# A change to a kernel

A Trainium2 kernel in raw Bass. Each change is traced through the code before it is run; then its result is given, and at the end why.

## The inputs

From the reference program:

~~~python
kernel_name = 'mk_adaln_d1_jaxref_r8_19fe72'
~~~

The reference program's inputs, by name, type and shape:

~~~text
L0_attn_x: float32 [8, 512, 256]
L0_attn_Wq: float32 [2048, 256]
L0_attn_Wk: float32 [512, 256]
L0_attn_Wv: float32 [512, 256]
L0_attn_Wo: float32 [256, 2048]
L0_ffn_gate_w: float32 [15, 256]
L0_ffn_w1: float32 [15, 176, 256]
L0_ffn_w2: float32 [15, 256, 176]
L0_ffn_w3: float32 [15, 176, 256]
L0_ffn_sw1: float32 [176, 256]
L0_ffn_sw2: float32 [256, 176]
L0_ffn_sw3: float32 [176, 256]
L0_c: float32 [8, 256]
L0_wmod: float32 [256, 1536]
~~~

## The kernel

This version passes the check below. Parts that the changes do not touch are left out, as marked.

~~~python
import math
from contextlib import ExitStack
import concourse.bass as bass
from concourse import mybir
def adaln_moe_kernel(nc, x, c_t, wmod, wqkv_t, wo_t, gate_t, w13_t, w2_t, rope, tabc, tokc, out):
    fp32, f16, bf16, u32 = mybir.dt.float32, mybir.dt.float16, mybir.dt.bfloat16, mybir.dt.uint32
    ALU, ACT, AX = mybir.AluOpType, mybir.ActivationFunctionType, mybir.AxisListType
    B, S, D = x.shape
    TT = S // 128
    KK = D // 128
    HD = 128
    NKV = 4
    NH = 16
    GRP = NH // NKV
# ... lines 15 to 17 left out
    E = gate_t.shape[1]
# ... lines 19 to 21 left out
    T = B * S
    W = D + 4
# ... lines 24 to 29 left out
    NT = NSH + NRT
    RSLOTS = 4
    STAGES = 4
    UNR = 8
    WSCALE = 16.0
    PSCALE = 1024.0
    SCALE = 1.0 / math.sqrt(HD)
    EPS = 1e-5
# ... lines 38 to 44 stand in the diff
            return stack.enter_context(nc.sbuf_tensor(name, shape, dt))
        def sem(name):
            return ctx.enter_context(nc.semaphore(name))
# ... lines 48 to 54 stand in the diff
        wqkv_hi = sb("wqkv_hi", [128, KK, NPROJ], f16, p1)
        wqkv_lo = sb("wqkv_lo", [128, KK, NPROJ], f16, p1)
# ... lines 57 to 59 left out
        rows_a = sb("rows_a", [128, 2, D], fp32, p1)
        hm_a = sb("hm_a", [128, TT, D], fp32, p1)
# ... lines 62 to 69 stand in the diff
        wo_lo = sb("wo_lo", [128, NH, D], f16, p1)
        hT_hi = sb("hT_hi", [128, KK, S], f16, p1)
        hT_lo = sb("hT_lo", [128, KK, S], f16, p1)
        gate_f = sb("gate_f", [128, KK, E], fp32, p1)
        gate_hi = sb("gate_hi", [128, KK, E], f16, p1)
        gate_lo = sb("gate_lo", [128, KK, E], f16, p1)
# ... lines 76 to 79 left out
        ones = sb("ones", [128, 128], f16, p1)
        upper = sb("upper", [128, 128], f16, p1)
# ... lines 82 to 90 left out
        rinv = sb("rinv", [128, GRP, TT], fp32, p1)
# ... lines 92 to 97 left out
        hot16 = sb("hot16", [128, TT, E], f16, p1)
        posa = sb("posa", [128, 3, TT, E], fp32, p1)
# ... lines 100 to 105 left out
        hm_b = sb("hm_b", [128, TT, W], fp32, p1)
        idxs = sb("idxs", [128, 2, TT], u32, p1)
        p1.close()
        p2 = ExitStack()
# ... lines 110 to 126 left out
        xT_hi = sb("xT_hi", [128, 2, KK, 128], f16, p2)
        xT_lo = sb("xT_lo", [128, 2, KK, 128], f16, p2)
        sg = sb("sg", [128, 2, INTER], fp32, p2)
        second = sb("second", [128, UNR], fp32, p2)
        goal = sb("goal", [128, UNR], u32, p2)
        gain = sb("gain", [128, UNR], fp32, p2)
# ... lines 133 to 138 stand in the diff
        yo = sb("yo", [128, 2, TT, D], fp32, p3)
        p3.close()
        wst = [pr[:, :, :].rearrange("p a b -> p (a b)")[:, 6 * D:6 * D + NPROJ],
# ... lines 142 to 149 left out
        ps = ctx.enter_context(nc.psum_tensor("ps", [128, 8, 512], fp32))
        mscr = nc.dram_tensor("mod_rows", (B, 6 * D), fp32, kind="Internal").ap()
        hd = nc.dram_tensor("expert_in", (NE * REG, W), fp32, kind="Internal").ap()
# ... lines 153 to 156 left out
        small_loaded = sem("small_loaded")
        consts_set = sem("consts_set")
        weights_hi_set, weights_lo_set = sem("weights_hi_set"), sem("weights_lo_set")
# ... lines 160 to 162 left out
        rows_b_loaded = sem("rows_b_loaded")
# ... lines 164 to 167 left out
        ln2_scaled, ln2_done = sem("ln2_scaled"), sem("ln2_done")
# ... lines 169 to 171 left out
        v_lo_set = sem("v_lo_set")
# ... lines 173 to 175 left out
        qk_hi_set = sem("qk_hi_set")
        qk_lo_set = sem("qk_lo_set")
# ... lines 178 to 185 stand in the diff
        x_updated = sem("x_updated")
        logits_ready, route_step = sem("logits_ready"), sem("route_step")
        logits_exp = sem("logits_exp")
        counts_ready, dest_rows_ready = sem("counts_ready"), sem("dest_rows_ready")
        running_counts = sem("running_counts")
        dest_step = sem("dest_step")
        row_scattered, shared_rows_stored = sem("row_scattered"), sem("shared_rows_stored")
# ... lines 193 to 214 left out
        choices_added, sum_gated = sem("choices_added"), sem("sum_gated")
        output_ready = sem("output_ready")
# ... lines 217 to 223 stand in the diff
        ROUTE = 8
        PIECE = NE * INTER
        P2 = [(w13_hi[:, k, h * PIECE:(h + 1) * PIECE], w13_lo[:, k, h * PIECE:(h + 1) * PIECE], 128, PIECE)
              for k in range(KK) for h in range(2)]
        P2 += [(w2_hi[:, m, h * 2048:(h + 1) * 2048], w2_lo[:, m, h * 2048:(h + 1) * 2048], HI, 2048)
# ... lines 229 to 241 stand in the diff
        hsh = hd[SH0:SH0 + T, 0:D].rearrange("(t p) d -> p t d", p=128)
        by_choice = yd.rearrange("(k t p) d -> p k t d", k=2, p=128)
        block = ctx.enter_context(nc.Block())
        def stages(u, r, routed=None):
# ... lines 246 to 274 left out
        def _(sp):
            sp.sem_inc(shared_rows_stored, 16)
# ... lines 277 to 279 left out
            sp.dma_start(xs[:, 0:TT, :], xd[:, 0:TT, :]).then_inc(x0_loaded, 16)
            for k in range(KK):
# ... lines 282 to 288 stand in the diff
            sp.wait_ge(mod_step, MODSTEPS)
            sp.dma_start(mscr[:, :], mrow).then_inc(mod_stored, 16)
            sp.wait_ge(mod_stored, 16)
            def mod_rows(dst, b, a, n, done):
                sp.dma_start(dst, mscr[bass.ds(b, 1), a * D:(a + n) * D].to_broadcast([128, n * D])).then_inc(done, 16)
            ra, rb = (t[:, :, :].rearrange("p a b -> p (a b)") for t in (rows_a, rows_b))
            mod_rows(ra, 0, 0, 2, rows_a_loaded)
            mod_rows(rb, 0, 2, 3, rows_b_loaded)
            sp.wait_ge(weights_lo_set, NPIECE)
# ... lines 298 to 312 stand in the diff
                    w2_t[(n - 2 * KK) // 2, :, (n % 2) * w:(n % 2 + 1) * w]
                sp.dma_start(stage[0:p, n % STAGES, 0:w], src).then_inc(piece_loaded[n % STAGES], 16)
            sp.wait_ge(qk_lo_set, B * NQK + RSLOTS)
# ... lines 316 to 327 stand in the diff
                stage_piece(n)
            sp.wait_ge(shared_rows_stored, 16 * (B + 1))
            sp.wait_ge(table_step, TABSTEPS)
            def load(j, r, w):
                at = sp.value_load(tab_r[0:1, bass.ds(j, 1)], min_val=0, max_val=PAD0)
                sp.dma_start(xt[:, r, 0:w], hd[bass.ds(at, 128), 0:w]).then_inc(tile_loaded[r], 16)
            for r in range(UNR):
                load(r, r, D)
            sp.dma_start(gates[:, :, :], mscr[:, 5 * D:6 * D].unsqueeze(0).to_broadcast([128, B, D])).then_inc(gates_loaded, 16)
# ... lines 337 to 358 left out
        def _(pool):
# ... lines 360 to 388 left out
            def modulate_rest(b):
                pool.wait_ge(ln2_scaled, b + 1)
                pool.wait_ge(shared_rows_stored, b * 16 + 16)
                pool.wait_ge(batch_sent, b + 1)
                nc.gpsimd.tensor_tensor(hm_b[:, :, 0:D], hc[:, :, :], rows_b[:, 1:2, :].to_broadcast([128, TT, D]),
                                        ALU.add).then_inc(ln2_done, 1)
            def rope_tile(b, n, r):
                pool.wait_ge(qk_swapped, n + (b * NQK + 1))
                pool.wait_ge(qk_rotated, n + (b * NQK + 1))
                nc.gpsimd.tensor_tensor(rt2[:, r, :], qsw[:, r, :], ropes[:, 1, :], ALU.mult).then_inc(sin_product, 1)
# ... lines 399 to 406 left out
            def normalise(b, h, slot):
                for q, i in enumerate(STRIPS):
                    w = 128 * (i + 1)
# ... lines 410 to 416 stand in the diff
                    nc.gpsimd.indirect_dma_start(
                        out=hd[:, :], out_offset=bass.IndirectOffsetOnAxis(ap=idxs[:, k, i:i + 1], axis=0),
                        in_=hm_b[:, i, :], in_offset=None).then_inc(row_scattered, 16)
            def begin_scatter(b):
                pool.wait_ge(dest_rows_ready, b + 1)
                pool.wait_ge(ln2_done, b + 1)
# ... lines 423 to 469 left out
            with pool.Fori(0, NE) as e:
                at = pool.value_load(runu[0:1, bass.ds(e, 1)], min_val=0, max_val=PAD0)
                pool.dma_start(hd[bass.ds(at, 128), :], zrow[:, :]).then_inc(pads_stored, 16)
            with pool.Fori(0, NRT // UNR) as u:
                for r in range(UNR):
                    pool.wait_ge(result_evacuated, u * UNR + (NSH + r + 1 + SLOTS))
                    pool.wait_ge(send_begun, u * UNR + (r + 1))
                    pool_carrier().then_inc(send_begun, 1)
                    nc.gpsimd.indirect_dma_start(
                        out=yd[:, :], out_offset=bass.IndirectOffsetOnAxis(ap=goal[:, r:r + 1], axis=0),
                        in_=ys[:, r, :], in_offset=None, bounds_check=2 * T - 1,
                        oob_is_err=False).then_inc(result_sent[r], 16)
            for b in range(B):
                pool.wait_ge(results_loaded[b % 4], 32 * (b // 4 + 1))
                nc.gpsimd.tensor_tensor(yk[:, b % 4, 0, :, :], yk[:, b % 4, 0, :, :], yk[:, b % 4, 1, :, :],
# ... lines 485 to 491 stand in the diff
            for k in range(KK):
                for a, b, f in SPANS:
                    nc.scalar.activation(wqkv_hi[:, k, a:b], wst[k][:, a:b], ACT.Copy,
                                         scale=f).then_inc(weights_hi_set, 1)
            act.wait_ge(wo_loaded, 16)
            nc.scalar.activation(wo_hi[:, :, :].rearrange("p a b -> p (a b)"), wo_st, ACT.Copy,
                                 scale=WSCALE).then_inc(weights_hi_set, 1)
            act.wait_ge(small_loaded, 64)
            nc.scalar.activation(gate_hi[:, :, :], gate_f[:, :, :], ACT.Copy, scale=WSCALE).then_inc(weights_hi_set, 1)
            def transposed_hi(n, bank):
                for k in range(KK):
                    act.wait_ge(rows_transposed, n * KK + (k + 1))
                    nc.scalar.copy(hT_hi[:, k, :], ps[:, bank + k, :]).then_inc(rows_t_hi, 1)
            def swap(b, n, bank, slot):
# ... lines 506 to 508 left out
                nc.scalar.copy(qsw[64:128, slot, :], ps[0:64, bank, :]).then_inc(qk_swapped, 1)
            def rot_hi(b, n, slot):
                act.wait_ge(qk_rotated, n + (b * NQK + 1 + SLOTS))
                nc.scalar.copy(qk_hi[:, n, :], rt1[:, slot, :]).then_inc(qk_hi_set, 1)
            def projections(b):
# ... lines 514 to 523 left out
                for m in range(TT):
                    act.wait_ge(v_product, b * TT + (m + 1))
                    nc.scalar.activation(v_hi[:, m, :], ps[:, 4 + m, :], ACT.Copy,
# ... lines 527 to 557 stand in the diff
                    nc.scalar.activation(ex[:, i, 0:E], lg[:, i, 0:E], ACT.Exp, bias=lsum[:, 0, i:i + 1],
                                         accum_out=lsum[:, 1, i:i + 1]).then_inc(logits_exp, 1)
            def attention(b, before=None):
# ... lines 561 to 578 stand in the diff
            with act.Fori(0, B - 1) as b:
# ... lines 580 to 582 left out
            def weights_hi(n):
                hi, lo, p, w = P2[n]
                act.wait_ge(piece_loaded[n % STAGES], 16 * (n // STAGES + 1))
                nc.scalar.activation(hi, stage[0:p, n % STAGES, 0:w], ACT.Copy, scale=WSCALE).then_inc(piece_hi_set, 1)
# ... lines 587 to 592 left out
            def tile_step(u, r, routed=None):
                for what, n, m, q, home in stages(u, r, routed):
                    if what == "t1":
                        act.wait_ge(tile_transposed, n + 1)
                        nc.scalar.copy(xT_hi[:, m % 2, :, :], pst1(m)).then_inc(tile_t_hi, 1)
                    if what == "up":
                        act.wait_ge(up_product, n + 1)
                        nc.scalar.activation(sg[:, m % 2, :], ps[:, 2 + m % 2, 0:INTER], ACT.Silu,
                                             scale=1.0 / WSCALE).then_inc(silu_gate, 1)
                    if what == "t2":
                        act.wait_ge(act_transposed, n + 1)
                        nc.scalar.copy(aT_hi[:, m % 2, :, :], pst2(m)).then_inc(act_t_hi, 1)
# ... lines 605 to 611 left out
        def _(dve):
            dve.sem_inc(qk_rotated, SLOTS)
            dve.sem_inc(head_lo_set, SLOTS)
# ... lines 615 to 621 stand in the diff
            dve.wait_ge(c_exp, 1)
            nc.vector.tensor_scalar(siluT[:, :, :], cE[:, :, :], 1.0, None, ALU.add).then_inc(silu_step, 1)
# ... lines 624 to 626 left out
            nc.vector.tensor_tensor(siluT[:, :, :], cE[:, :, :], cT[:, :, :], ALU.mult).then_inc(silu_step, 1)
# ... lines 628 to 665 left out
            for j, (a, neg, ab) in enumerate(((2, mneg, mabs), (5, mneg2, mabs2))):
# ... lines 667 to 671 left out
                nc.vector.tensor_scalar(neg, m, 0.0, 2.0, ALU.is_ge, ALU.mult).then_inc(mod_step, 1)
                nc.vector.tensor_scalar(ab, ab, 0.25, None, ALU.max).then_inc(mod_step, 1)
                dve.wait_ge(mod_step, 7 + 6 * j)
                nc.vector.tensor_scalar(neg, neg, 1.0, None, ALU.subtract).then_inc(mod_step, 1)
                dve.wait_ge(mod_step, 8 + 6 * j)
                nc.vector.tensor_tensor(m, neg, ab, ALU.mult).then_inc(mod_step, 1)
            n = 0
            for k in range(KK):
                for a, b, f in SPANS:
                    n += 1
                    dve.wait_ge(weights_hi_set, n)
                    nc.vector.scalar_tensor_tensor(wqkv_lo[:, k, a:b], wst[k][:, a:b], f,
                                                   wqkv_hi[:, k, a:b], ALU.mult, ALU.subtract).then_inc(weights_lo_set, 1)
            def other_weights_lo():
                dve.wait_ge(weights_hi_set, n + 1)
                nc.vector.scalar_tensor_tensor(wo_lo[:, :, :].rearrange("p a b -> p (a b)"), wo_st, WSCALE,
                                               wo_hi[:, :, :].rearrange("p a b -> p (a b)"),
                                               ALU.mult, ALU.subtract).then_inc(weights_lo_set, 1)
                dve.wait_ge(weights_hi_set, n + 2)
                nc.vector.scalar_tensor_tensor(gate_lo[:, :, :], gate_f[:, :, :], WSCALE, gate_hi[:, :, :],
# ... lines 692 to 698 stand in the diff
                    nc.vector.tensor_tensor(hT_lo[:, k, :], ps[:, bank + k, :], hT_hi[:, k, :],
                                            ALU.subtract).then_inc(rows_t_lo, 1)
            def rot_cos(b, n, bank, slot):
                dve.wait_ge(qk_swapped, n + (b * NQK + 1))
                dve.wait_ge(qk_lo_set, n + (b * NQK + 1))
                nc.vector.tensor_tensor(rt1[:, slot, :], ps[:, bank, :], ropes[:, 0, :],
                                        ALU.mult).then_inc(cos_product, 1)
            def rot_sum(b, n, slot):
                dve.wait_ge(cos_product, n + (b * NQK + 1 + QBANKS))
                dve.wait_ge(sin_product, n + (b * NQK + 1 + SLOTS))
                nc.vector.tensor_tensor(rt1[:, slot, :], rt1[:, slot, :], rt2[:, slot % 2, :],
                                        ALU.add).then_inc(qk_rotated, 1)
            def rot_lo(b, n, slot):
                dve.wait_ge(qk_hi_set, n + (b * NQK + 1))
                nc.vector.tensor_tensor(qk_lo[:, n, :], rt1[:, slot, :], qk_hi[:, n, :],
                                        ALU.subtract).then_inc(qk_lo_set, 1)
# ... lines 715 to 733 left out
            def values_lo(b, tiles):
                for m in tiles:
                    dve.wait_ge(v_hi_set, b * TT + (m + 1))
                    nc.vector.scalar_tensor_tensor(v_lo[:, m, :], ps[:, 4 + m, :], 1.0 / WSCALE, v_hi[:, m, :],
# ... lines 738 to 774 stand in the diff
                maxima(b * NH, 0)
                if before is not None:
                    normalise(before * 2 + 2, before * TT, before)
                inverse(b * NH, 0)
                values_lo(b, (0, 1))
                maxima(b * NH + 1, 1)
# ... lines 781 to 788 stand in the diff
                    first = 1
                    for r, part in enumerate((router_logits, router_choice, router_marks, router_rows)):
                        head(b, r, r, False, before if r == 3 else None)
                        part(before)
                with dve.Fori(first, NKV - 1) as g:
                    for r in range(GRP):
# ... lines 795 to 797 left out
            def residual(b):
                dve.wait_ge(head_projected, b * NH + NH)
                dve.wait_ge(rows_b_loaded, b * 16 + 16)
                nc.vector.scalar_tensor_tensor(xn[:, :, :], ps[:, 0:TT, 0:D], 1.0 / WSCALE,
                                               rows_b[:, 0:1, :].to_broadcast([128, TT, D]),
                                               ALU.mult, ALU.mult).then_inc(out_gated, 1)
                dve.wait_ge(out_gated, b + 1)
                nc.vector.tensor_tensor(xs[:, bass.ds(b * TT, TT), :], xs[:, bass.ds(b * TT, TT), :], xn[:, :, :],
                                        ALU.add).then_inc(x_updated, 1)
                dve.wait_ge(x_updated, b + 1)
            def router_logits(b):
                dve.wait_ge(logits_ready, b + 1)
# ... lines 810 to 829 left out
            def router_marks(b):
# ... lines 831 to 840 left out
                nc.vector.tensor_scalar(hot16[:, :, :], rep[:, 1, :, 0:E], -2.0, None, ALU.is_equal).then_inc(route_step, 1)
                dve.wait_ge(route_step, b * ROUTE + 8)
                nc.vector.tensor_tensor(hot[:, 0, :, :], hot[:, 2, :, :], hot[:, 1, :, :], ALU.subtract).then_inc(dest_step, 1)
# ... lines 844 to 853 stand in the diff
                dve.wait_ge(dest_step, b * 5 + 4)
                nc.vector.tensor_reduce(posf[:, :, :], posa[:, 0:2, :, :], AX.X, ALU.add).then_inc(dest_step, 1)
                dve.wait_ge(dest_step, b * 5 + 5)
                dve.wait_ge(batch_sent, b + 1)
                nc.vector.tensor_copy(hm_b[:, :, D], posf[:, 1, :])
                nc.vector.tensor_copy(hm_b[:, :, D + 1], tok[:, bass.ds(b * TT, TT)])
# ... lines 860 to 892 left out
            dve.wait_ge(running_counts, B + 1)
# ... lines 894 to 898 left out
            def row(t, shape, axis=None):
                return t.unsqueeze(axis).to_broadcast(shape)
            c0 = lambda at, n: tc[0:1, at:at + n]
# ... lines 902 to 907 stand in the diff
            m = tcb[:, 0:E * 32].rearrange("p (e k) -> p e k", k=32)
            then(nc.vector.tensor_tensor(m, row(cnt, [128, E, 32], 2), row(call(C_K, 32), [128, E, 32], 1), ALU.is_gt))
            then(nc.vector.tensor_reduce(tiles, m, AX.X, ALU.add))
            m = tcb[:, 0:E * E].rearrange("p (e k) -> p e k", k=E)
            then(nc.vector.tensor_tensor(m, row(tiles, [128, E, E], 1), call(C_TRI, E * E).rearrange("p (e k) -> p e k", k=E),
                                         ALU.mult))
# ... lines 914 to 917 left out
            col = [tcol[:, k:k + 1] for k in range(6)]
# ... lines 919 to 937 left out
            def tile_step(u, r, routed=None):
                for what, n, m, q, home in stages(u, r, routed):
# ... lines 940 to 962 left out
                    if what == "dn":
                        dve.wait_ge(down_product, n + 1)
                        if not home:
# ... lines 966 to 971 left out
                            nc.vector.tensor_tensor(x_tile, x_tile, ys[:, m, :], ALU.add).then_inc(shared_added, 1)
# ... lines 973 to 977 left out
                        nc.vector.tensor_scalar(ys[:, m, :], ps[:, 6 + m % 2, 0:D], gain[:, m:m + 1], 1.0 / WSCALE,
                                                ALU.mult, ALU.mult).then_inc(result_evacuated, 1)
            dve.wait_ge(gates_loaded, 16)
            run_tiles(dve, tile_step)
            for b in range(B):
                dve.wait_ge(choices_added, b + 1)
                total = yk[:, b % 4, 0, :, :]
                nc.vector.tensor_tensor(total, total, gates[:, b:b + 1, :].to_broadcast([128, TT, D]),
                                        ALU.mult).then_inc(sum_gated, 1)
# ... lines 987 to 989 left out
                nc.vector.tensor_tensor(yo[:, b % 2, :, :], total, xs[:, b * TT:(b + 1) * TT, :],
# ... lines 991 to 996 stand in the diff
                return nc.tensor.matmul(dst, a_lo, b_hi, start=False, stop=last, skip_group_check=True)
# ... lines 998 to 1004 left out
            pe.wait_ge(consts_set, 12)
            def transposes(hm, b):
                pe.wait_ge(*((ln1_done, b + 1) if hm is hm_a else (ln2_done, b + 1)))
# ... lines 1008 to 1028 left out
            def project_out(b, h, first=False):
                pe.wait_ge(head_lo_set, h + (b * NH + 1 + SLOTS))
                for i in range(TT):
                    t = slice(i * 128, (i + 1) * 128)
# ... lines 1033 to 1042 stand in the diff
                        pe.wait_ge(exp_done, h * TT + (b * (NH * TT) + E_DONE[i]))
                    if marks is not None and i == 1:
                        count(marks)
                    split_product(ps[:, bank, col:col + w], qk_hi[:, h + NKV, q], qk_lo[:, h + NKV, q],
                                  qk_hi[:, g, 0:w], qk_lo[:, g, 0:w], True, False)
                    last = nc.tensor.matmul(ps[:, bank, col + i * 128:col + w], identb[:, :], maskb[:, :],
# ... lines 1049 to 1090 stand in the diff
                    transposes(hm_b, before)
                    for r in range(GRP):
# ... lines 1093 to 1104 stand in the diff
                    t = slice(i * 128, (i + 1) * 128)
                    for k in range(KK):
                        last = split_product(ps[:, 7, i * 16:i * 16 + E], hT_hi[:, k, t], hT_lo[:, k, t],
                                             gate_hi[:, k, :], gate_lo[:, k, :], k == 0, k == KK - 1)
                last.then_inc(logits_ready, 1)
            def count(b):
                pe.wait_ge(route_step, b * ROUTE + ROUTE)
# ... lines 1112 to 1126 stand in the diff
            pe.wait_ge(rows_t_lo, KK)
            pe.wait_ge(weights_lo_set, 3 * KK)
            with pe.Fori(0, NQK // 4) as u:
                project(0, u)
            project_v(0)
            pe.wait_ge(weights_lo_set, NPIECE)
            attention(0)
            with pe.Fori(0, B - 1) as b:
                out_heads(b)
                pe.wait_ge(head_lo_set, b * NH + (NH + SLOTS))
# ... lines 1137 to 1159 left out
            def load_experts(u):
                at, many = (u * UNR, min(UNR + 2, NT - u * UNR)) if isinstance(u, int) else (u * UNR, UNR + 2)
# ... lines 1162 to 1204 left out
def kernel(**inputs):
# ... lines 1206 to 1209 left out
    B, S, D = g["L0_attn_x"].shape
    E, INTER, _ = g["L0_ffn_w1"].shape
# ... lines 1212 to 1218 left out
    HD, WSCALE = 128, np.float32(16.0)
# ... lines 1220 to 1225 left out
    tabc = np.concatenate([
# ... lines 1227 to 1240 left out
~~~

## The check

Each version is built for the chip and then run in the instruction-level simulator with its race detector on. The run must end, and the outputs must be finite and agree with the reference within bounds. A version can fail by a data race, a semaphore race, a deadlock, NaN or inf, wrong values, a read of memory that it has not written, or a refusal by the build. The simulator fills memory that was never written with NaN and refuses most reads of bytes that still belong to an earlier tile.

## Change 1, to the kernel above

~~~diff
--- before.py
+++ after.py
@@ -38,7 +38,7 @@
     NEG = -1e30
     PW = 1280
     P_AT = [0, 128, 384, 768]
-    PT_AT = [0, 512, 1024, 896]
+    NB = PW // 128
     ctx = ExitStack()
     with ctx:
         def sb(name, shape, dt, stack=ctx):
@@ -48,7 +48,7 @@
         xs = sb("xs", [128, B * TT, D], fp32)
         tok = sb("tok", [128, B * TT], fp32)
         run = sb("run", [128, E], fp32)
-        tc = sb("tc", [128, tabc.shape[0]], fp32)
+        tc0 = sb("tc0", [128, E], fp32)
         ident = sb("ident", [128, 128], fp32)
         carry = sb("carry", [128, 3], fp32)
         p1 = ExitStack()
@@ -62,8 +62,8 @@
         v_hi = sb("v_hi", [128, TT, NKV * HD], f16, p1)
         v_lo = sb("v_lo", [128, TT, NKV * HD], f16, p1)
         pr = sb("pr", [128, GRP, PW], fp32, p1)
-        pt_hi = sb("pt_hi", [128, 2, PW], f16, p1)
-        pt_lo = sb("pt_lo", [128, 2, PW], f16, p1)
+        pw = sb("pw", [128, 2, NB, 2, 128], f16, p1)
+        pt = sb("pt", [128, 2, NB, 2, 128], f16, p1)
         qk_hi = sb("qk_hi", [128, NQK, S], f16, p1)
         qk_lo = sb("qk_lo", [128, NQK, S], f16, p1)
         wo_hi = sb("wo_hi", [128, NH, D], f16, p1)
@@ -133,6 +133,7 @@
         hh = sb("hh", [128, 2, INTER], fp32, p2)
         aT_hi = sb("aT_hi", [HI, 2, 2, 128], f16, p2)
         aT_lo = sb("aT_lo", [HI, 2, 2, 128], f16, p2)
+        tc = sb("tc", [128, tabc.shape[0]], fp32, p2)
         p2.close()
         p3 = ExitStack()
         yk = sb("yk", [128, 4, 2, TT, D], fp32, p3)
@@ -178,8 +179,10 @@
         scores_ready, max_ready = sem("scores_ready"), sem("max_ready")
         sum_inverted, probs_ready = sem("sum_inverted"), sem("probs_ready")
         exp_done = sem("exp_done")
-        probs_transposed, probs_t_hi = sem("probs_transposed"), sem("probs_t_hi")
-        probs_t_lo = sem("probs_t_lo")
+        probs_hi, probs_lo = sem("probs_hi"), sem("probs_lo")
+        pt_loaded = [sem("pt_loaded0"), sem("pt_loaded1")]
+        table_loaded = sem("table_loaded")
+        scaling_begun, transposes_begun = sem("scaling_begun"), sem("transposes_begun")
         pv_product, head_hi_set = sem("pv_product"), sem("head_hi_set")
         head_lo_set = sem("head_lo_set")
         head_projected, out_gated = sem("head_projected"), sem("out_gated")
@@ -217,7 +220,7 @@
         output_stored = [sem("output_stored0"), sem("output_stored1")]
         SLOTS = 2
         QBANKS = 4
-        PTB = 3
+        AHEAD = 4
         HEAD0 = 6
         SPANS = ((0, NKV * HD, WSCALE), (NKV * HD, VAT, WSCALE * SCALE), (VAT, NPROJ, WSCALE))
         NPIECE = 3 * KK + 2
@@ -229,13 +232,13 @@
                for m in range(2) for h in range(2)]
         NP2 = len(P2)
         STRIPS = [3, 0, 2, 1]
-        S_BANK = {3: (0, 0), 0: (1, 0), 2: (1, 128), 1: (2, 0)}
+        S_BANK = [{3: (0, 0), 0: (1, 0), 2: (1, 128), 1: (2, 0)},
+                  {3: (3, 0), 0: (4, 0), 2: (4, 128), 1: (5, 0)}]
+        R_BANK = 5
         E_DONE = {3: 1, 0: 3, 1: 4}
         R_AT = 384
         S_READY = {3: 1, 0: 2, 2: 2, 1: 3}
         M_READY = {3: 1, 0: 3, 2: 3, 1: 4}
-        PT_BANK = [(3, 0), (4, 0), (5, 0), (4, 384)]
-        PT_EVAC = [(3, 0, 512), (4, 512, 512), (5, 1024, 256)]
         C_E0, C_K, C_TRI, C_J, C_SE, C_SR = 0, 16, 48, 48 + E * E, 48 + E * E + NRT, 48 + E * E + NRT + NSH
         xd = x.rearrange("b (t p) d -> p (b t) d", p=128)
         od = out.rearrange("b (t p) d -> p (b t) d", p=128)
@@ -282,7 +285,7 @@
                 sp.dma_start(wst[k], wqkv_t[k * 128:(k + 1) * 128, :]).then_inc(wqkv_loaded, 16)
             sp.dma_start(ropes[:, :, :], rope.rearrange("c p s -> p c s")).then_inc(small_loaded, 16)
             sp.dma_start(gate_f[:, :, :], gate_t.rearrange("(k p) e -> p k e", p=128)).then_inc(small_loaded, 16)
-            sp.dma_start(tc[:, :], tabc.rearrange("(a n) -> a n", a=1).to_broadcast([128, tabc.shape[0]])).then_inc(small_loaded, 16)
+            sp.dma_start(tc0[:, :], tabc[0:E].rearrange("(a n) -> a n", a=1).to_broadcast([128, E])).then_inc(small_loaded, 16)
             sp.dma_start(tok[:, :], tokc[:, :]).then_inc(small_loaded, 16)
             sp.dma_start(wo_st.rearrange("p (h d) -> p h d", h=NH),
                          wo_t.rearrange("(h p) d -> p h d", p=128)).then_inc(wo_loaded, 16)
@@ -298,15 +301,34 @@
             sp.dma_start(xs[:, TT:, :], xd[:, TT:, :]).then_inc(x_loaded, 16)
             sp.wait_ge(ln1_done, 1)
             mod_rows(ra, 1, 0, 2, rows_a_loaded)
+            def transpose_p(b, h, r):
+                H = h + b * NH
+                sp.wait_ge(probs_lo, H + 1)
+                sp.wait_ge(pv_product, H + 1)
+                sp.sem_inc(transposes_begun, 1)
+                for i in STRIPS:
+                    n = P_AT[i] // 128
+                    sp.dma_start_transpose(
+                        pt[:, r % 2, n:n + i + 1, :, :].rearrange("p a c q -> p (a c) q"),
+                        pw[:, r % 2, n:n + i + 1, :, :].rearrange("p a c q -> p (a c q)")).then_inc(pt_loaded[r % 2], 16)
+            def next_rows_b(b):
+                sp.wait_ge(ln2_done, b + 1)
+                mod_rows(rb, b + 1, 2, 3, rows_b_loaded)
+                sp.dma_start(hsh[:, bass.ds(b * TT, TT), :], hm_b[:, :, 0:D]).then_inc(shared_rows_stored, 16)
+            for h in range(NH):
+                transpose_p(0, h, h % GRP)
             with sp.Fori(0, B - 2) as b:
                 sp.wait_ge(ln1_done, b + 2)
                 mod_rows(ra, b + 2, 0, 2, rows_a_loaded)
-                sp.wait_ge(ln2_done, b + 1)
-                mod_rows(rb, b + 1, 2, 3, rows_b_loaded)
-                sp.dma_start(hsh[:, bass.ds(b * TT, TT), :], hm_b[:, :, 0:D]).then_inc(shared_rows_stored, 16)
-            sp.wait_ge(ln2_done, B - 1)
-            mod_rows(rb, B - 1, 2, 3, rows_b_loaded)
-            sp.dma_start(hsh[:, (B - 2) * TT:(B - 1) * TT, :], hm_b[:, :, 0:D]).then_inc(shared_rows_stored, 16)
+                for r in range(GRP):
+                    transpose_p(b + 1, r, r)
+                next_rows_b(b)
+                with sp.Fori(1, NKV) as g:
+                    for r in range(GRP):
+                        transpose_p(b + 1, g * GRP + r, r)
+            for r in range(GRP):
+                transpose_p(B - 1, r, r)
+            next_rows_b(B - 2)
             def stage_piece(n):
                 hi, lo, p, w = P2[n]
                 src = w13_t[n // 2, :, (n % 2) * w:(n % 2 + 1) * w] if n < 2 * KK else \
@@ -316,12 +338,17 @@
             sp.wait_ge(v_lo_set, B * TT)
             for n in range(STAGES - 1):
                 stage_piece(n)
-            sp.wait_ge(pv_product, B * NH)
+            with sp.Fori(1, NKV) as g:
+                for r in range(GRP):
+                    transpose_p(B - 1, g * GRP + r, r)
+            sp.wait_ge(pv_product, B * NH + SLOTS)
             stage_piece(STAGES - 1)
             for n in range(STAGES, STAGES + 3):
                 sp.wait_ge(piece_lo_set, n - STAGES + 1)
                 stage_piece(n)
             sp.wait_ge(ln2_done, B)
+            sp.wait_ge(logits_ready, B)
+            sp.dma_start(tc[:, :], tabc.rearrange("(a n) -> a n", a=1).to_broadcast([128, tabc.shape[0]])).then_inc(table_loaded, 16)
             sp.dma_start(hsh[:, (B - 1) * TT:, :], hm_b[:, :, 0:D]).then_inc(shared_rows_stored, 16)
             for n in range(STAGES + 3, NP2):
                 sp.wait_ge(piece_lo_set, n - STAGES + 1)
@@ -410,7 +437,8 @@
                     p = pr[:, slot, P_AT[i]:P_AT[i] + w]
                     if q == 0:
                         pool.wait_ge(sum_inverted, h + (b * NH + 1))
-                    last = nc.gpsimd.tensor_tensor(p, p, rinv[:, slot, i:i + 1].to_broadcast([128, w]), ALU.mult)
+                        pool.sem_inc(scaling_begun, 1)
+                    last = nc.gpsimd.tensor_scalar(p, p, rinv[:, slot, i:i + 1], PSCALE, ALU.mult, ALU.mult)
                 last.then_inc(probs_ready, 1)
             def scatter(i):
                 for k in range(2):
@@ -485,7 +513,7 @@
                                         ALU.add).then_inc(choices_added, 1)
         @block.scalar
         def _(act):
-            act.sem_inc(exp_done, TT)
+            act.sem_inc(exp_done, 2 * TT)
             act.wait_ge(c_loaded, 32)
             nc.scalar.activation(cE[:, :, :], cT[:, :, :], ACT.Exp, scale=-1.0).then_inc(c_exp, 1)
             act.wait_ge(wqkv_loaded, 32)
@@ -527,31 +555,34 @@
                                          scale=1.0 / WSCALE).then_inc(v_hi_set, 1)
             def exps(H, slot, strips=STRIPS):
                 for i in strips:
-                    bank, col = S_BANK[i]
+                    bank, col = S_BANK[slot % 2][i]
                     w = 128 * (i + 1)
                     act.wait_ge(max_ready, H * TT + M_READY[i])
                     nc.scalar.activation(pr[:, slot, P_AT[i]:P_AT[i] + w], ps[:, bank, col:col + w], ACT.Exp,
                                          bias=negm[:, slot, i:i + 1],
                                          accum_out=rsum[:, slot, i:i + 1]).then_inc(exp_done, 1)
-            def transposed_p(H, slot):
-                for n, (bank, at, w) in enumerate(PT_EVAC):
-                    act.wait_ge(probs_transposed, H * PTB + (n + 1))
-                    nc.scalar.activation(pt_hi[:, slot, at:at + w], ps[:, bank, 0:w], ACT.Copy,
-                                         scale=PSCALE).then_inc(probs_t_hi, 1)
-            def head(b, h, r, last=False, logits=None):
+            def split_p(b, g, r):
+                act.wait_ge(probs_ready, b * NH + g * GRP + (r + 1))
+                turn = b * (NH // 2) + g * (GRP // 2) + r // 2
+                if not (isinstance(turn, int) and turn == 0):
+                    act.wait_ge(pt_loaded[r % 2], turn * (16 * TT))
+                nc.scalar.copy(pw[:, r % 2, :, 0, :],
+                               pr[:, r % GRP, :].rearrange("p (n q) -> p n q", q=128)).then_inc(probs_hi, 1)
+            def head(b, g, r, last=False, logits=None):
+                h = g * GRP + r
                 H = h + b * NH
-                if not last or h < NH - 1:
-                    transposed_p(H + 1, (r + 1) % 2)
                 if logits is not None:
                     router_exps(logits)
-                more = not last or h < NH - 3
+                more = not last or h < NH - AHEAD
                 if more:
-                    exps(H + 3, (r + 3) % GRP, STRIPS[:3])
-                act.wait_ge(pv_product, H + 1)
+                    exps(H + AHEAD, r, STRIPS[:3])
+                act.wait_ge(pv_product, H + 1 + SLOTS)
                 nc.scalar.activation(qk_hi[:, NKV + h, :], ps[:, 6 + r % 2, :], ACT.Copy,
                                      scale=1.0 / PSCALE).then_inc(head_hi_set, 1)
                 if more:
-                    exps(H + 3, (r + 3) % GRP, STRIPS[3:])
+                    exps(H + AHEAD, r, STRIPS[3:])
+                if not last or h < NH - 3:
+                    split_p(b, g, r + 3)
             def router_exps(b):
                 act.wait_ge(route_step, b * ROUTE + 2)
                 for i in range(TT):
@@ -561,18 +592,21 @@
                 exps(b * NH, 0)
                 exps(b * NH + 1, 1)
                 exps(b * NH + 2, 2)
-                transposed_p(b * NH, 0)
+                split_p(b, 0, 0)
+                exps(b * NH + 3, 3)
+                split_p(b, 0, 1)
+                split_p(b, 0, 2)
                 first = 0
                 if before is not None:
                     transposed_hi(before * 2 + 2, 6)
                     first = 1
                     for r in range(GRP):
-                        head(b, r, r, False, before if r == 1 else None)
+                        head(b, 0, r, False, before if r == 1 else None)
                 with act.Fori(first, NKV - 1) as g:
                     for r in range(GRP):
-                        head(b, g * GRP + r, r)
+                        head(b, g, r)
                 for r in range(GRP):
-                    head(b, NH - GRP + r, r, True)
+                    head(b, NKV - 1, r, True)
             transposed_hi(0, 6)
             projections(0)
             attention(0)
@@ -615,7 +649,6 @@
             dve.sem_inc(result_evacuated, SLOTS)
             dve.sem_inc(shared_added, UNR)
             dve.sem_inc(cos_product, QBANKS)
-            dve.sem_inc(probs_t_lo, PTB)
             dve.sem_inc(goal_set, NSH)
             dve.sem_inc(qk_lo_set, RSLOTS)
             dve.wait_ge(consts_set, 12)
@@ -692,7 +725,7 @@
                                                ALU.mult, ALU.subtract).then_inc(weights_lo_set, 1)
                 dve.wait_ge(weights_lo_set, NPIECE)
                 dve.wait_ge(small_loaded, 64)
-                nc.vector.tensor_copy(run[:, :], tc[:, C_E0:C_E0 + E]).then_inc(running_counts, 1)
+                nc.vector.tensor_copy(run[:, :], tc0[:, :]).then_inc(running_counts, 1)
             def transposed_lo(n, bank):
                 for k in range(KK):
                     dve.wait_ge(rows_t_hi, n * KK + (k + 1))
@@ -738,37 +771,33 @@
                                                    ALU.mult, ALU.subtract).then_inc(v_lo_set, 1)
             def maxima(H, slot, strips=STRIPS, rows_of=None):
                 for i in strips:
-                    bank, col = S_BANK[i]
+                    bank, col = S_BANK[slot % 2][i]
                     dve.wait_ge(scores_ready, H * 3 + S_READY[i])
                     if rows_of is not None and i == 1:
                         expert_rows(rows_of)
                     nc.vector.tensor_reduce(negm[:, slot, i:i + 1], ps[:, bank, col:col + 128 * (i + 1)], AX.X,
                                             ALU.max, negate=True).then_inc(max_ready, 1)
             def inverse(H, slot):
-                dve.wait_ge(exp_done, H * TT + 2 * TT)
+                dve.wait_ge(exp_done, H * TT + 3 * TT)
                 nc.vector.reciprocal(rinv[:, slot, :], rsum[:, slot, :]).then_inc(sum_inverted, 1)
-            def transposed_p(H, slot, parts=range(PTB)):
-                for n in parts:
-                    bank, at, w = PT_EVAC[n]
-                    dve.wait_ge(probs_t_hi, H * PTB + (n + 1))
-                    nc.vector.scalar_tensor_tensor(pt_lo[:, slot, at:at + w], ps[:, bank, 0:w], PSCALE,
-                                                   pt_hi[:, slot, at:at + w], ALU.mult, ALU.subtract).then_inc(probs_t_lo, 1)
+            def split_p(H, slot):
+                dve.wait_ge(probs_hi, H + 1)
+                nc.vector.tensor_tensor(pw[:, slot % 2, :, 1, :], pr[:, slot, :].rearrange("p (n q) -> p n q", q=128),
+                                        pw[:, slot % 2, :, 0, :], ALU.subtract).then_inc(probs_lo, 1)
             def head(b, h, r, last=False, rows_of=None):
                 H = h + b * NH
-                after, more = not last or h < NH - 1, not last or h < NH - 3
+                more = not last or h < NH - AHEAD
                 if more:
-                    maxima(H + 3, (r + 3) % GRP, STRIPS[:3])
-                if after:
-                    transposed_p(H + 1, (r + 1) % 2, (0, 1))
+                    maxima(H + AHEAD, r, STRIPS[:3])
+                if not last or h < NH - 2:
+                    split_p(H + 2, (r + 2) % GRP)
                 if more:
-                    maxima(H + 3, (r + 3) % GRP, STRIPS[3:], rows_of)
-                if after:
-                    transposed_p(H + 1, (r + 1) % 2, (2,))
-                if more:
-                    inverse(H + 3, (r + 3) % GRP)
+                    maxima(H + AHEAD, r, STRIPS[3:], rows_of)
                 dve.wait_ge(head_hi_set, H + 1)
                 nc.vector.scalar_tensor_tensor(qk_lo[:, NKV + h, :], ps[:, 6 + r % 2, :], 1.0 / PSCALE,
                                                qk_hi[:, NKV + h, :], ALU.mult, ALU.subtract).then_inc(head_lo_set, 1)
+                if more:
+                    inverse(H + AHEAD, r)
             def attention(b, before=None):
                 if before is not None:
                     statistics(before * 2 + 2, before * TT)
@@ -781,8 +810,11 @@
                 values_lo(b, (2, 3))
                 inverse(b * NH + 1, 1)
                 maxima(b * NH + 2, 2)
+                maxima(b * NH + 3, 3)
                 inverse(b * NH + 2, 2)
-                transposed_p(b * NH, 0)
+                split_p(b * NH, 0)
+                inverse(b * NH + 3, 3)
+                split_p(b * NH + 1, 1)
                 first = 0
                 if before is not None:
                     transposed_lo(before * 2 + 2, 6)
@@ -844,10 +876,10 @@
             def expert_rows(b):
                 dve.wait_ge(counts_ready, b + 1)
                 dve.wait_ge(running_counts, b + 1)
-                nc.vector.tensor_tensor(posa[:, 2, :, :], ps[:, 2, R_AT:R_AT + TT * 16].rearrange("p (t e) -> p t e", e=16)[:, :, 0:E],
+                nc.vector.tensor_tensor(posa[:, 2, :, :], ps[:, R_BANK, R_AT:R_AT + TT * 16].rearrange("p (t e) -> p t e", e=16)[:, :, 0:E],
                                         run[:, :].unsqueeze(1).to_broadcast([128, TT, E]), ALU.add).then_inc(dest_step, 1)
                 dve.wait_ge(dest_step, b * 5 + 2)
-                nc.vector.tensor_tensor(run[:, :], run[:, :], ps[:, 2, R_AT + TT * 16:R_AT + TT * 16 + E], ALU.add).then_inc(running_counts, 1)
+                nc.vector.tensor_tensor(run[:, :], run[:, :], ps[:, R_BANK, R_AT + TT * 16:R_AT + TT * 16 + E], ALU.add).then_inc(running_counts, 1)
             def router_rows(b):
                 nc.vector.tensor_tensor(posa[:, 0, :, :], posa[:, 2, :, :], hot[:, 1, :, :], ALU.mult).then_inc(dest_step, 1)
                 nc.vector.tensor_tensor(posa[:, 1, :, :], posa[:, 2, :, :], hot[:, 0, :, :], ALU.mult).then_inc(dest_step, 1)
@@ -902,6 +934,7 @@
             call = lambda at, n: tc[:, at:at + n]
             tcb = ys[:, 0:2, :].rearrange("p a b -> p (a b)")
             cnt, tiles, cum, off, base = (tcnt[:, k, :] for k in range(5))
+            dve.wait_ge(table_loaded, 16)
             then(nc.vector.tensor_copy(runu[:, 0:E], run[0:1, :]))
             then(nc.vector.tensor_scalar(runu[:, E:NE], c0(C_E0 + E, 1), float(T), None, ALU.add))
             then(nc.vector.tensor_tensor(cnt, run[:, :], call(C_E0, E), ALU.subtract))
@@ -991,6 +1024,7 @@
                                         ALU.add).then_inc(output_ready, 1)
         @block.tensor
         def _(pe):
+            pe.sem_inc(pv_product, SLOTS)
             def split_product(dst, a_hi, a_lo, b_hi, b_lo, first, last):
                 nc.tensor.matmul(dst, a_hi, b_hi, start=first, stop=False, skip_group_check=True)
                 nc.tensor.matmul(dst, a_hi, b_lo, start=False, stop=False, skip_group_check=True)
@@ -1033,10 +1067,10 @@
                     last = split_product(ps[:, i, 0:D], qk_hi[:, h + NKV, t], qk_lo[:, h + NKV, t], wo_hi[:, h, :],
                                          wo_lo[:, h, :], first, True)
                 last.then_inc(head_projected, 1)
-            def scores(b, h, g, marks=None):
+            def scores(b, h, r, g, marks=None):
                 pe.wait_ge(qk_lo_set, h + (b * NQK + NKV + 1 + RSLOTS))
                 for i in STRIPS:
-                    bank, col = S_BANK[i]
+                    bank, col = S_BANK[r % 2][i]
                     w = 128 * (i + 1)
                     q = slice(i * 128, (i + 1) * 128)
                     if i != 2:
@@ -1049,42 +1083,27 @@
                                             start=False, stop=True, skip_group_check=True)
                     if i != 0:
                         last.then_inc(scores_ready, 1)
-            def transpose_p(b, h, r):
-                H = h + b * NH
-                pe.wait_ge(probs_ready, H + 1)
-                for j in (0, 1, 3, 2):
-                    bank, col = PT_BANK[j]
-                    if j != 3:
-                        pe.wait_ge(probs_t_lo, H * PTB + (j + 1))
-                    for i in range(j, TT):
-                        at = P_AT[i] + 128 * j
-                        last = nc.tensor.transpose(ps[:, bank, col + (i - j) * 128:col + (i - j + 1) * 128],
-                                                   pr[:, r, at:at + 128], ident[:, :])
-                    if j != 1:
-                        last.then_inc(probs_transposed, 1)
-            def head(b, h, r, g, last=False, marks=None, routed=None):
-                H = h + b * NH
-                if not last or h < NH - 1:
-                    transpose_p(b, h + 1, (r + 1) % GRP)
-                if not last or h < NH - 3:
-                    scores(b, h + 3, g if r == 0 else g + 1, marks)
+            def head(b, g, r, last=False, marks=None, routed=None):
+                h = g * GRP + r
+                if not last:
+                    scores(b, h + AHEAD, r, g + 1, marks)
                 if routed is not None:
                     pe.wait_ge(rows_t_lo, routed * (2 * KK) + 3 * KK)
-                pe.wait_ge(head_lo_set, H + 1)
-                for j in range(TT):
-                    pe.wait_ge(probs_t_lo, H * PTB + (PTB + (1, 2, 3, 3)[j]))
-                    at, w = PT_AT[j], 512 - 128 * j
-                    vs = bass.ds(g * HD, HD)
-                    a = slice(at, at + w)
-                    end = split_product(ps[:, 6 + r % 2, 128 * j:512], v_hi[:, j, vs], v_lo[:, j, vs],
-                                        pt_hi[:, r % 2, a], pt_lo[:, r % 2, a], j == 0, j == TT - 1)
+                pe.wait_ge(head_lo_set, b * NH + (h + 1))
+                pe.wait_ge(pt_loaded[r % 2], (b * (NH // 2) + g * (GRP // 2) + (r // 2 + 1)) * (16 * TT))
+                vs = bass.ds(g * HD, HD)
+                for i in range(TT):
+                    for j in range(i + 1):
+                        n = P_AT[i] // 128 + j
+                        end = split_product(ps[:, 6 + r % 2, 128 * i:128 * i + 128], v_hi[:, j, vs], v_lo[:, j, vs],
+                                            pt[:, r % 2, n, 0, :], pt[:, r % 2, n, 1, :], j == 0, j == i)
                 end.then_inc(pv_product, 1)
             def attention(b, before=None):
-                for h in range(2):
-                    scores(b, h, 0)
-                scores(b, 2, 0)
+                scores(b, 0, 0, 0)
+                pe.wait_ge(v_lo_set, b * TT + 2)
+                for h in range(1, AHEAD):
+                    scores(b, h, h, 0)
                 pe.wait_ge(v_lo_set, b * TT + TT)
-                transpose_p(b, 0, 0)
                 first = 0
                 if before is not None:
                     first = 1
@@ -1093,12 +1112,12 @@
                         if r == 1:
                             logits(before, before * 2 + 2)
                             pe.wait_ge(route_step, before * ROUTE + 1)
-                        head(b, r, r, 0, False, before if r == 3 else None, before if r == 0 else None)
+                        head(b, 0, r, False, before if r == 3 else None, before if r == 0 else None)
                 with pe.Fori(first, NKV - 1) as g:
                     for r in range(GRP):
-                        head(b, g * GRP + r, r, g)
+                        head(b, g, r)
                 for r in range(GRP):
-                    head(b, NH - GRP + r, r, NKV - 1, True)
+                    head(b, NKV - 1, r, True)
             def logits(b, n):
                 pe.wait_ge(rows_t_lo, n * KK + KK)
                 for i in range(TT):
@@ -1112,15 +1131,15 @@
                 for i in range(TT):
                     at = R_AT + i * 16
                     for j in range(i + 1):
-                        nc.tensor.matmul(ps[:, 2, at:at + E], (upper if j == i else ones)[:, :], hot16[:, j, :],
+                        nc.tensor.matmul(ps[:, R_BANK, at:at + E], (upper if j == i else ones)[:, :], hot16[:, j, :],
                                          start=(j == 0), stop=(j == i), skip_group_check=True)
                 at = R_AT + TT * 16
                 for j in range(TT):
-                    last = nc.tensor.matmul(ps[:, 2, at:at + E], ones[:, :], hot16[:, j, :],
+                    last = nc.tensor.matmul(ps[:, R_BANK, at:at + E], ones[:, :], hot16[:, j, :],
                                             start=(j == 0), stop=(j == TT - 1), skip_group_check=True)
                 last.then_inc(counts_ready, 1)
             def out_heads(b):
-                pe.wait_ge(exp_done, b * (NH * TT) + (NH * TT + TT))
+                pe.wait_ge(exp_done, b * (NH * TT) + (NH * TT + 2 * TT))
                 for h in range(HEAD0):
                     project_out(b, h, h == 0)
             transposes(hm_a, 0)
~~~

### Trace

1. The diff, in order.
   - `PT_AT` goes and `NB = 10` arrives.
   - `tc` becomes `tc0` [128,E] at the base, and the full `tc` moves to the end of p2.
   - `pt_hi/pt_lo` become f16 `pw`, `pt` [128,2,10,2,128].
   - Semaphores: `probs_hi`, `probs_lo`, `pt_loaded[2]`, `table_loaded` and two `_begun` counters replace `probs_t*`.
   - `S_BANK` splits by parity into banks 0-2 and 3-5; `R_BANK = 5`; `AHEAD = 4`.
   - SP gains `transpose_p` and the late `tc` load.
   - Pool scales by `rinv` and PSCALE together.
   - `exp_done` starts at 8 and `pv_product` at 2.
   - ACT and DVE gain `split_p`; PE loses its P transposes and loops PV over (i, j).

2. Layout of P. Strips of `pr` start at 0, 128, 384, 768 with widths 128, 256, 384, 512, covering all 1280 columns. So `pw` blocks start at n = 0, 1, 3, 6 with i+1 blocks each, and the last is 9. ACT writes half `0`, DVE writes `pr` minus half 0 into half `1`, and both cover every block. No unwritten byte reaches the transpose.

3. Values. Pool now yields p·1024, at most 1024, which fits f16. The old PSCALE in the evacuation is gone, and the head copy still uses `1.0 / PSCALE`. PE uses `v_hi[:, j, vs]` as [key, HD] and `pt[:, r % 2, n, 0, :]` as [key, query], giving [HD, query] in columns 128i. Four accumulation groups open one after another in a bank. The Trainium skill's PSUM page says `first_mm` clears bits, not data; each group ends at j == i before the next starts, so nothing is lost.

4. Is the transpose legal? Two-byte dtype, 128 partitions, SBUF destination, issue from SP: these meet the DMA page's constraints. Offsets are multiples of 512 bytes inside the buffer. All transposes come from one stream, so the two-stream corruption does not apply. How the builder treats the three-axis operands is not printed; blockwise [128, n, 128] on both sides is consistent with the PE reader.

5. Can `pt_loaded` be met by the wrong increments? Head H adds 4·16 = 64 to parity H%2. ACT waits `turn * 64` with turn = H//2: H=2 waits 64 (head 0), H=3 waits 64 on the other semaphore, H=17 waits 512. PE waits (H//2+1)·64. Head H+2's DMAs need `pv_product >= H+3`, which with the initial 2 means PE has finished head H, past its full wait. ACT's wait precedes its own split of H, without which head H cannot transpose. Partial counts from two heads never mix.

6. Buffer reuse. `pt` slot: SP waits `pv_product >= H+1`, so head H-2 is consumed. `pw` slot: the ACT wait above covers the DMA read, and DVE's read came before `probs_lo`. `pr[:, r]` is rewritten by `exps(H+4)`, which needs `max_ready` from DVE after DVE's `split_p(H)`. `rinv` and `negm`: DVE has already waited for the consumers through `probs_hi` and `exp_done`. These close.

7. Score banks. The PE wait for head H' is 4H'+`E_DONE`, minus the initial 8: (H'-2)·4+1, 3 or 4, exactly the strips of the same-parity predecessor. `inverse` waits 4H+12 = 8+4(H+1), all four strips. First use of 3-5: `pe.wait_ge(v_lo_set, b * TT + 2)` lies between heads 0 and 1. DVE gives it after evacuating banks 4 and 5 and after the earlier `residual`, which reads banks 0-3, so bank 3 is free as well. `out_heads` waits 64+8 per batch, all exps done.

8. `count` uses bank 5, columns 384 to 462, beside strip 1 (columns 0-255). It is issued at r == 3 for head 7, an odd head, so strip 1 is in bank 5. DVE's `expert_rows` sits in `maxima(7, 3, STRIPS[3:], rows_of)` after `scores_ready`, and ACT's read waits for that maximum. Head 9 writes bank 5 only after head 7's exp. No collision.

9. Deadlock in steady state, at head H. PE issues scores H+4 (exps of H+2 were issued earlier), then needs `pt_loaded` for H, which needs DVE's `split_p(H)` from DVE head H-2. DVE head H waits `probs_hi` H+3, given by ACT at the end of its head H-1. That in turn needs `probs_ready` H+3, from DVE's `inverse(H+2)` in head H-2. ACT's `pt_loaded` wait for H+2 needs the transposes of H, gated by PE head H-2. Each edge points backward.

10. Prologue and end. ACT runs exps 0, 1, 2, split 0, exps 3, splits 1, 2; DVE runs maxima 2, 3, inverse 2, split 0, inverse 3, split 1. Split 0 needs only inverse 0, and inverse 3 follows exps 3. At the end ACT splits h+3 for h < 13 and DVE splits h+2 for h < 14, both reaching head 15; PE drops scores in the last group, ACT and DVE at h >= 12. Counts agree.

11. SP order. Does `next_rows_b(b)` stall heads? It comes after four transposes of batch b+1, and `ln2_done` b+1 is needed by PE's `transposes(hm_b, before)` before head 0 anyway. The next `rows_a` load is issued before the transposes. Pool's `modulate_rest` needs the store of the previous batch, issued one iteration earlier.
   Pool's placing of `begin_scatter` is in lines left out. DVE's head 3 now needs `probs_ready` 6, where the old PE needed 5, so scaling must reach head 5 before that wait; the printed lines do not settle this.

12. `tc`. `run` is seeded from `tc0` = `tabc[0:E]`, the same values as before; `small_loaded` still totals 64. DVE waits `table_loaded` 16 before the first printed `c0` and `call` uses. The load overwrites p1 space: `ln2_done` B implies the last projection out is finished (`wo`, `qk` read), and `logits_ready` B that `hT` and `gate` are read. Exact addresses are left out; p1 grows by 10240 bytes of `pw`+`pt` while the full `tc` leaves the base, and the total cannot be formed. Does the added `logits_ready` wait stall SP? Seven pieces are staged before it; the order of the rest on ACT is left out.

13. Pool's `tensor_scalar` takes an SBUF pointer scalar plus an fp32 immediate, which is legal and touches no PSUM. The new `sem_inc` counters have no waiter, and every printed `pv_product` waiter that needs it got SLOTS.

14. No printed line yields a fault. The riskiest new access is the transpose into `pt` beside PE reads, closed by `sp.wait_ge(pv_product, H + 1)`. What remains are the unseen Pool order, the overlay under `tc`, and the builder's reading of the transposing call. The forecast is a pass.

Verdict before the run: it passes the check (chance of passing: 70 in 100).

### Result

The version passed the check. It also gave the right result on a Trainium2 chip.

## Why change 1 passed

A near version failed with a data race:

~~~text
RaceCondition: Single-core race (core 0)
READ(gate_lo) without proper synchronization with prior op WRITE(tc) that updates table_loaded to 16, but this READ only waited on table_loaded >= 0. The prior op is SDMA packets on HWDGE queue of SP (qSPDynamicHW) engines 0,1,2,3,4,5,6,7,8,9,10,11,12,13,14,15 (#554 on engine 0).
Prior Instruction I-405 :  SP DMACopy wait:S[ln2_done]>=8 out=[dt.float32@tc_set:[[417, 128], [1, 417]]] in=[dt.float32@tabc_set:[[0, 128], [1, 417]]] queue=qSPDynamicHW mode=Copy oob_is_err=True cce_op=AluOpType.bypass single_packet=False ant_dge_precooked=True  update:S[table_loaded]+=16
[cut]
~~~

From that version to this one:

~~~diff
--- before.py
+++ after.py
@@ -183,4 +183,5 @@
         pt_loaded = [sem("pt_loaded0"), sem("pt_loaded1")]
         table_loaded = sem("table_loaded")
+        scaling_begun, transposes_begun = sem("scaling_begun"), sem("transposes_begun")
         pv_product, head_hi_set = sem("pv_product"), sem("head_hi_set")
         head_lo_set = sem("head_lo_set")
@@ -305,5 +306,5 @@
                 sp.wait_ge(probs_lo, H + 1)
                 sp.wait_ge(pv_product, H + 1)
-                sp.wait_ge(weights_lo_set, NPIECE)
+                sp.sem_inc(transposes_begun, 1)
                 for i in STRIPS:
                     n = P_AT[i] // 128
@@ -347,4 +348,5 @@
                 stage_piece(n)
             sp.wait_ge(ln2_done, B)
+            sp.wait_ge(logits_ready, B)
             sp.dma_start(tc[:, :], tabc.rearrange("(a n) -> a n", a=1).to_broadcast([128, tabc.shape[0]])).then_inc(table_loaded, 16)
             sp.dma_start(hsh[:, (B - 1) * TT:, :], hm_b[:, :, 0:D]).then_inc(shared_rows_stored, 16)
@@ -436,5 +438,5 @@
                     if q == 0:
                         pool.wait_ge(sum_inverted, h + (b * NH + 1))
-                        pool.wait_ge(consts_set, 12)
+                        pool.sem_inc(scaling_begun, 1)
                     last = nc.gpsimd.tensor_scalar(p, p, rinv[:, slot, i:i + 1], PSCALE, ALU.mult, ALU.mult)
                 last.then_inc(probs_ready, 1)
~~~

The weakest place is the late load of `tc`. That buffer moved to the end of the `p2` stack, which is allocated after `p1.close()`, so it can lie on `p1` bytes still in use. The message confirms this: WRITE(`tc`) collides with READ(`gate_lo`).

The near version issued the load after `sp.wait_ge(ln2_done, B)` alone, and its message prints `wait:S[ln2_done]>=8`. That count is too early. `ln2_done` is raised when Pool finishes `hm_b`; PE transposes those rows next, and only then does `logits` multiply `hT_hi`/`hT_lo` by `gate_hi`/`gate_lo`. The part of the message shown names no reading instruction; the only printed read of `gate_lo` is in `logits`, so the reader is a router matmul, likely the last batch's.

This version adds `sp.wait_ge(logits_ready, B)` before the DMA. `last.then_inc(logits_ready, 1)` sits on the last matmul of `logits`. Matmuls complete in program order, as the Trainium skill's TensorE page states, so count B means every gate read is over.

The deciding rule comes from the code and the message: a DMA into reused bytes that compute instructions read must wait until every such read is over, not only for the producer of a reader's input. The other hunks between the two versions touch neither `tc` nor `gate_lo`.

The trace in hindsight. The forecast was right. Step 12 decided it: it gives "`logits_ready` B that `hT` and `gate` are read", the very wait the near version lacked. Step 14 nevertheless ranks the transpose into `pt` as riskiest, where the near run failed at `tc`.



The recounts hold: 64 per head on `pt_loaded`, 8+4(H+1) for `inverse`, seven staged pieces, 10240 bytes of net growth for `pw` and `pt`.

The Pool order in step 11, the claim on bank 3 in step 7, and the SP stall and `ln2_done` claim in step 12 rested on left-out lines; step 4 left open how the builder takes the transposes. The pass settles build, space and hang for this run, and the separate chip run gave the right result.

To carry over. When a constant table is moved into bytes that an earlier phase's buffers occupied, find the last reader of each overlaid buffer and make the load wait on a count that covers that read's completion; a count raised before that read, as `ln2_done` is before the router matmuls, is not enough.
